# A change to a kernel

A Trainium2 kernel in raw Bass. Each change is traced through the code before it is run; then its result is given, and at the end why.

## The inputs

From the reference program:

~~~python
kernel_name = 'mk_flamingo_gated_d1_seqx_r4_7540d6'
~~~

The reference program's inputs, by name, type and shape:

~~~text
x: float32 [64, 128, 512]
ctx_512: float32 [64, 128, 128]
g_xattn: float32 [1]
g_ffn: float32 [1]
L0_ffn_Wr: float32 [512, 32]
L0_ffn_Wg: float32 [32, 512, 352]
L0_ffn_Wu: float32 [32, 512, 352]
L0_ffn_Wd: float32 [32, 352, 512]
L0_ffn_Wsg: float32 [512, 1408]
L0_ffn_Wsu: float32 [512, 1408]
L0_ffn_Wsd: float32 [1408, 512]
L0_ffn_Wse: float32 [512, 1]
~~~

## The kernel

This version passes the check below. Parts that the changes do not touch are left out, as marked.

~~~python
import concourse.bass as bass
from concourse import mybir
from contextlib import ExitStack
F32 = mybir.dt.float32
F32R = mybir.dt.float32r
U32 = mybir.dt.uint32
I32 = mybir.dt.int32
ALU = mybir.AluOpType
ACT = mybir.ActivationFunctionType
AX = mybir.AxisListType
NB, S, E = 64, 128, 512
NH, NKV, D = 32, 8, 16
G = NH // NKV
KC = E // 128
TOK = NB * S
NE, TOPK, CAP = 32, 4, 64
# ... lines 17 to 19 left out
NC = 4
# ... lines 21 to 23 left out
NPAIR = NE // 2
FEC = [(0, 128), (128, 128), (256, FE - 256)]
def wait(eng, sem, value):
    if not isinstance(value, int) or value > 0:
        eng.wait_ge(sem, value)
def alone(eng, sem):
    eng.sem_inc(sem, 1)
class Count:
    def __init__(self, sem):
        self.sem, self.at, self.base, self.turn = sem, 0, 0, 0
    def inc(self, ins, n=1):
        self.at += n
        ins.then_inc(self.sem, n)
    def value(self):
        return self.base + self.at + self.turn
    def wait(self, eng):
        eng.wait_ge(self.sem, self.value())
class Batch:
# ... lines 42 to 52 left out
        return self.pair + self.off // 2
    @property
    def par(self):
        return self.off % 2
    @property
    def ok(self):
        return not isinstance(self.pair, int) or 0 <= self.n < NB
def build(nc, x, ctx_in, g_xattn, g_ffn, Wr, Wg, Wu, Wd, Wsg, Wsu, Wsd, Wse, out):
    x_t = x
    out_rows = out.rearrange("b s e -> (b s) e")
    xn_dram = nc.dram_tensor("xn_rows", (TOK, E), F32, kind="Internal").ap()
    xT_dram = nc.dram_tensor("xn_cols", (KC, 128, TOK), F32, kind="Internal").ap()
    rw_dram = nc.dram_tensor("route_rows", (TOK, 2 * TOPK), F32, kind="Internal").ap()
    stack = ExitStack()
    with stack:
        def maker(scope):
            def sb(name, shape, dt=F32):
                return scope.enter_context(nc.sbuf_tensor(name, shape, dt))
            def ps(name, shape, dt=F32):
                return scope.enter_context(nc.psum_tensor(name, shape, dt))
            def sem(name):
                return scope.enter_context(nc.semaphore(name))
            return sb, ps, sem
        sb, _, sem = maker(stack)
        ident = sb("ident", [128, 128])
        tanh_x = sb("tanh_x", [128, 1])
        tanh_f = sb("tanh_f", [128, 1])
        slot_idx = sb("slot_idx", [128, NPAIR], U32)
        half_idx = sb("half_idx", [CAP, 2, NPAIR], U32)
        half_tok = sb("half_tok", [CAP, 2, NPAIR], U32)
        half_used = sb("half_used", [CAP, 2, NPAIR])
        gate_s = sb("gate_s", [128, NB])
        routing = stack.enter_context(ExitStack())
        sb, _, _ = maker(routing)
        top_val = sb("top_val", [128, NB * TOPK])
        top_idx = sb("top_idx", [128, NB * TOPK])
        gate_z = sb("gate_z", [128, NB])
        with ExitStack() as scope:
            sb, ps, sem = maker(scope)
            xs = [sb(f"xs{i}", [128, E]) for i in range(2)]
            xres = [sb(f"xres{i}", [128, E]) for i in range(2)]
            kv = [sb(f"kv{i}", [128, NKV * D]) for i in range(2)]
            vals = [sb(f"vals{i}", [128, NKV, 32]) for i in range(2)]
            ks = sb("ks", [128, NKV, 64])
            qraw = [sb(f"qraw{i}", [128, E]) for i in range(2)]
            qs = [sb(f"qs{i}", [128, NC, G, 2, 64]) for i in range(2)]
            qt = [sb(f"qt{i}", [128, NC, G * 128], F32R) for i in range(2)]
            kt = [sb(f"kt{i}", [128, NC, 2 * 128], F32R) for i in range(2)]
            probs = [sb(f"probs{i}", [128, 2 * 512]) for i in range(4)]
            ot_sb = [sb(f"ot_sb{i}", [128, 512]) for i in range(2)]
            o_sb = sb("o_sb", [128, E])
            rec = sb("rec", [128, 16])
            x2 = [sb(f"x2_{i}", [128, E]) for i in range(2)]
            xn = [sb(f"xn_{i}", [128, E]) for i in range(2)]
            xnT = [sb(f"xnT{i}", [128, KC, 128]) for i in range(2)]
            wr = sb("wr", [128, KC, NE + 1])
            negmax = [sb(f"negmax{i}", [128, 8]) for i in range(2)]
            mt = [sb(f"mt{i}", [8, 128], F32R) for i in range(2)]
            st1, st2 = sb("st1", [128, 6]), sb("st2", [128, 6])
            mv1 = [sb(f"mv1_{i}", [128, 2]) for i in range(2)]
            mv2 = [sb(f"mv2_{i}", [128, 2]) for i in range(2)]
            ve1, rs1 = sb("ve1", [128, 1]), sb("rs1", [128, 1])
            ve2, rs2 = sb("ve2", [128, 1]), sb("rs2", [128, 1])
            mhalf = sb("mhalf", [128, 1])
            lg = sb("lg", [128, NE + 1])
            v8 = sb("v8", [128, 8])
            i8 = sb("i8", [128, 8], U32)
            gx, gf = sb("gx", [128, 1]), sb("gf", [128, 1])
            p_max = ps("p_max", [128, 2, 512])
            p_exp = ps("p_exp", [128, 2, 512])
# ... lines 123 to 129 stand in the diff
            v_in = [sem(f"v_in{i}") for i in range(2)]
            mrow_in = [sem(f"mrow_in{i}") for i in range(2)]
            x2_out = [sem(f"x2_out{i}") for i in range(2)]
            xn_out = [sem(f"xn_out{i}") for i in range(2)]
            xnT_out = [sem(f"xnT_out{i}") for i in range(2)]
            wr_in, g_in = sem("wr_in"), sem("g_in")
            spare_d, spare_p, spare_s = sem("spare_d"), sem("spare_p"), sem("spare_s")
            consts, tanh_done = sem("consts"), sem("tanh_done")
            pads, id0 = sem("pads"), sem("id0")
            rs1_done, rs2_done, qraw_done = sem("rs1_done"), sem("rs2_done"), sem("qraw_done")
            top_done, kept = sem("top_done"), sem("kept")
            stat1, stat2 = sem("stat1"), sem("stat2")
            ks_done, qs_done, xn_done = sem("ks_done"), sem("qs_done"), sem("xn_done")
            pool_chain, dve_chain = sem("pool_chain"), sem("dve_chain")
            tq_mm, k_mm, p1_mm, p2_mm = sem("tq_mm"), sem("k_mm"), sem("p1_mm"), sem("p2_mm")
            pv_mm, ot_mm, mt_mm = sem("pv_mm"), sem("ot_mm"), sem("mt_mm")
            xnT_mm, lg_mm = sem("xnT_mm"), sem("lg_mm")
            max_done, exp_done, tq_done = sem("max_done"), sem("exp_done"), sem("tq_done")
            kt_done, pv_done, mt_done = sem("kt_done"), sem("pv_done"), sem("mt_done")
            ot_done, x2_done, xnT_done, lg_done = sem("ot_done"), sem("x2_done"), sem("xnT_done"), sem("lg_done")
            FIRST, LAST = 5, 61
            def iterations(eng, body, count=None):
                for b in range(FIRST):
                    body(Batch((b - 1) // 2, b - 2 * ((b - 1) // 2)))
                start = count.at if count else 0
                with eng.Fori((FIRST - 1) // 2, (LAST - 1) // 2) as pair:
                    if count:
                        count.turn = (pair - (FIRST - 1) // 2) * count.per_turn
                    body(Batch(pair, 1))
                    body(Batch(pair, 2))
                if count:
                    assert count.at - start == count.per_turn, count.at - start
                    count.turn = 0
                    count.at = start + count.per_turn * ((LAST - FIRST) // 2)
                for b in range(LAST, NB + 4):
                    body(Batch((b - 1) // 2, b - 2 * ((b - 1) // 2)))
            block = scope.enter_context(nc.Block())
            @block.sync
            def _(sp):
                sp.dma_start(wr[:, :, 0:NE], Wr.rearrange("(k p) e -> p k e", p=128)).then_inc(wr_in, 16)
                sp.dma_start(wr[:, :, NE:NE + 1], Wse.rearrange("(k p) e -> p k e", p=128),
                             allow_slow_non_contiguous=True).then_inc(wr_in, 16)
                sp.dma_start(gx[:, :], g_xattn.rearrange("(a n) -> a n", a=1).to_broadcast([128, 1])).then_inc(g_in, 16)
                sp.dma_start(gf[:, :], g_ffn.rearrange("(a n) -> a n", a=1).to_broadcast([128, 1])).then_inc(g_in, 16)
                def load_in(b):
                    wait(sp, qraw_done, b.n - 1)
                    sp.dma_start(xs[b.par][:, :], x_t[b.n]).then_inc(x_in[b.par], 16)
                    wait(sp, ks_done, b.n - 1)
                    sp.dma_start(kv[b.par][:, :], ctx_in[b.n]).then_inc(kv_in[b.par], 16)
                def body(B):
                    if isinstance(B.n, int) and B.n == 0:
                        load_in(B)
                        load_in(B + 1)
                        load_in(B + 2)
                    for c in range(NC):
                        m = (B - 1, 3) if c == 0 else (B, c - 1)
                        if m[0].ok:
                            b, cc = m
                            wait(sp, mt_done, 4 * b.n + cc + 1)
                            for g2 in range(2):
                                sp.dma_start(qt[b.par][64 * g2:64 * g2 + 1, cc, :].bitcast(F32),
                                             mt[cc % 2][4 * g2:4 * g2 + 4, :].bitcast(F32)).then_inc(mrow_in[cc % 2], 16)
                        if c == 0:
                            if (B - 1).ok:
                                wait(sp, x2_done, (B - 1).n - 1)
                                sp.dma_start(xres[(B - 1).par][:, :], x_t[(B - 1).n]).then_inc(xres_in[(B - 1).par], 16)
                            if (B - 3).ok:
                                b = B - 3
                                wait(sp, xn_done, b.n + 1)
                                sp.dma_start(xn_dram[bass.ts(b.n, 128), :], xn[b.par][:, :]).then_inc(xn_out[b.par], 16)
                        if c == 1:
                            if (B + 3).ok:
                                load_in(B + 3)
                            if B.ok:
# ... lines 204 to 206 left out
                                sp.dma_start(vals[B.par][:, :, 0:D], ctx_in[B.n].rearrange("t (g d) -> t g d", d=D)).then_inc(v_in[B.par], 16)
                            if (B - 3).ok:
                                b = B - 3
                                wait(sp, xnT_done, b.n + 1)
                                alone(sp, spare_s)
                                sp.dma_start(xT_dram[:, :, bass.ts(b.n, 128)].rearrange("k p t -> p k t"), xnT[b.par][:, :, :]).then_inc(xnT_out[b.par], 16)
                        if c == 2 and (B - 2).ok:
                            b = B - 2
                            wait(sp, x2_done, b.n + 1)
                            sp.dma_start(out_rows[bass.ts(b.n, 128), :], x2[b.par][:, :]).then_inc(x2_out[b.par], 16)
                iterations(sp, body)
                for s in (x2_out, xn_out, xnT_out):
                    for i in range(2):
                        sp.wait_ge(s[i], 16 * (NB // 2))
            @block.gpsimd
            def _(pool):
                nc.gpsimd.memset(ident[:, :], 0.0).then_inc(id0, 1)
                pool.wait_ge(id0, 1)
                nc.gpsimd.affine_select(out=ident[:, :], in_=ident[:, :], compare_op=ALU.not_equal, fill=1.0, base=0,
                                        pattern=[[-1, 128]], channel_multiplier=1).then_inc(consts, 1)
                nc.gpsimd.memset(mhalf[:, :], -0.5).then_inc(id0, 1)
                pool.wait_ge(id0, 2)
                pool.wait_ge(pads, 8)
                chain = Count(pool_chain)
                def inverse_root(b, stat, mv, ve, rs, used, done):
                    pool.wait_ge(stat, b.n + 1)
                    alone(pool, spare_p)
                    chain.inc(nc.gpsimd.tensor_scalar(ve[:, :], mv[b.par][:, 1:2], EPS, None, ALU.add))
                    chain.wait(pool)
                    wait(pool, used, b.n)
                    alone(pool, spare_p)
                    nc.gpsimd.tensor_tensor(rs[:, :], ve[:, :], mhalf[:, :], ALU.pow).then_inc(done, 1)
                def k_stacks(b):
                    pool.wait_ge(kv_in[b.par], 16 * (b.half + 1))
                    wait(pool, k_mm, b.n)
                    alone(pool, spare_p)
                    kin = kv[b.par][:, :].rearrange("p (g d) -> p g d", d=D)
                    nc.gpsimd.tensor_scalar(ks[:, :, 16:32].bitcast(F32R), kin, 1.0, 0.0, ALU.mult, ALU.add)
                    chain.inc(nc.gpsimd.tensor_scalar(ks[:, :, 48:64].bitcast(F32R), kin, 1.0, 0.0, ALU.mult, ALU.add))
                    chain.wait(pool)
                    nc.gpsimd.tensor_tensor(ks[:, :, 32:48], kin, ks[:, :, 16:32], ALU.subtract).then_inc(ks_done, 1)
                def q_stacks(b):
                    pool.wait_ge(qraw_done, b.n + 1)
                    wait(pool, tq_mm, 4 * (b.n - 1))
                    alone(pool, spare_p)
                    def stack(part, g2):
                        return qs[b.par][:, :, :, g2, 16 * part:16 * part + 16]
                    def heads(g2):
                        return qraw[b.par][:, :].rearrange("p (c g i d) -> p c g i d", g=2, i=G, d=D)[:, :, g2, :, :]
                    for part in (1, 2):
                        for g2 in range(2):
                            last = nc.gpsimd.tensor_scalar(stack(part, g2).bitcast(F32R), heads(g2), 1.0, 0.0, ALU.mult, ALU.add)
                    chain.inc(last)
                    chain.wait(pool)
                    for g2 in range(2):
                        last = nc.gpsimd.tensor_tensor(stack(3, g2), heads(g2), stack(1, g2), ALU.subtract)
                    last.then_inc(qs_done, 1)
                def body(B):
                    if isinstance(B.n, int) and B.n == 0:
                        inverse_root(B, stat1, mv1, ve1, rs1, qraw_done, rs1_done)
                        k_stacks(B)
                        q_stacks(B)
                        inverse_root(B + 1, stat1, mv1, ve1, rs1, qraw_done, rs1_done)
                    if (B + 1).ok:
                        k_stacks(B + 1)
                        q_stacks(B + 1)
                    if (B + 2).ok:
                        inverse_root(B + 2, stat1, mv1, ve1, rs1, qraw_done, rs1_done)
                    if (B - 2).ok:
                        inverse_root(B - 2, stat2, mv2, ve2, rs2, xn_done, rs2_done)
                    b = B - 4
                    if b.ok:
                        pool.wait_ge(top_done, b.n + 1)
                        alone(pool, spare_p)
                        nc.gpsimd.tensor_copy(top_val[:, bass.ts(b.n, TOPK)], v8[:, 0:TOPK])
                        nc.gpsimd.tensor_copy(gate_z[:, bass.ts(b.n, 1)], lg[:, NE:NE + 1])
                        nc.gpsimd.tensor_copy(top_idx[:, bass.ts(b.n, TOPK)], i8[:, 0:TOPK]).then_inc(kept, 1)
                chain.per_turn = 2 * (1 + 1 + 1 + 1)
                iterations(pool, body, chain)
            @block.scalar
            def _(act):
                act.wait_ge(g_in, 32)
                nc.scalar.activation(tanh_x[:, :], gx[:, :], ACT.Tanh).then_inc(tanh_done, 1)
                nc.scalar.activation(tanh_f[:, :], gf[:, :], ACT.Tanh).then_inc(tanh_done, 1)
                act.wait_ge(pads, 8)
# ... lines 292 to 299 stand in the diff
                    wait(act, p2_mm, 4 * (b.n - 2) + c + 1)
                    nc.scalar.activation(qt[b.par][:, c, :], p_tq[:, :], ACT.Copy).then_inc(tq_done, 1)
                def pv_evac(b, s):
                    act.wait_ge(pv_mm, 2 * b.n + s + 1)
                    wait(act, ot_mm, 2 * (b.n - 1) + s + 1)
                    nc.scalar.activation(ot_sb[s][:, :], p_pv[:, :], ACT.Copy).then_inc(pv_done, 1)
                def body(B):
                    if isinstance(B.n, int) and B.n == 0:
                        k_evac(B)
                        q_evac(B, 0)
                    for c in range(NC):
                        b = B - 1
                        if b.ok:
                            act.wait_ge(p2_mm, 4 * b.n + c + 1)
# ... lines 314 to 325 stand in the diff
                            pv_evac(B - 1, 0)
                        if c == 3 and (B + 1).ok:
                            k_evac(B + 1)
                        if c < 3 and B.ok:
                            q_evac(B, c + 1)
                        if c == 3 and (B + 1).ok:
                            q_evac(B + 1, 0)
                        b, cc = (B - 1, 3) if c == 0 else (B, c - 1)
# ... lines 334 to 340 stand in the diff
                for i in range(2):
                    nc.vector.memset(vals[i][:, :, 16:32], 0.0).then_inc(pads, 1)
                dve.wait_ge(pads, 2)
                for i in range(2):
                    nc.vector.memset(vals[i][:, :, 16:17], 1.0).then_inc(pads, 1)
                for i in range(2):
                    nc.vector.memset(qs[i][:, :, :, :, 0:16], 0.0).then_inc(pads, 1)
                nc.vector.memset(kt[0][:, :, :].bitcast(F32), 0.0)
                nc.vector.memset(kt[1][:, :, :].bitcast(F32), 0.0).then_inc(pads, 1)
                nc.vector.memset(ks[:, :, 0:16], 0.0).then_inc(dve_chain, 1)
                chain = Count(dve_chain)
                chain.at = 1
                chain.wait(dve)
                nc.vector.memset(ks[:, :, 0:1], 1.0).then_inc(pads, 1)
                dve.wait_ge(consts, 1)
                dve.wait_ge(tanh_done, 2)
                def stats(b, source, st, mv, done):
                    chain.inc(nc.vector.bn_stats(st[:, :], source))
                    chain.wait(dve)
                    alone(dve, spare_d)
                    nc.vector.bn_aggr(mv[b.par][:, :], st[:, :]).then_inc(done, 1)
                def stats_x(b):
                    dve.wait_ge(x_in[b.par], 16 * (b.half + 1))
                    stats(b, xs[b.par][:, :], st1, mv1, stat1)
                def layer_norm(b, source, mv, rs, ready, target, done):
                    dve.wait_ge(ready, b.n + 1)
                    nc.vector.tensor_scalar(target[b.par][:, :], source[b.par][:, :], mv[b.par][:, 0:1], rs[:, 0:1],
                                            ALU.subtract, ALU.mult).then_inc(done, 1)
                def norm_x(b):
                    wait(dve, qs_done, b.n - 1)
                    layer_norm(b, xs, mv1, rs1, rs1_done, qraw, qraw_done)
                def normalise(b, s):
                    dve.wait_ge(ot_mm, 2 * b.n + s + 1)
                    v = p_ot[:, :].rearrange("p (i q r) -> p i q r", i=G, q=4)
                    chain.inc(nc.vector.reciprocal(rec[:, :].rearrange("p (i q) -> p i q", i=G), v[:, :, :, D]))
                    chain.wait(dve)
                    if s == 0:
                        wait(dve, x2_done, b.n)
                    ov = o_sb[:, 256 * s:256 * s + 256].rearrange("p (q i d) -> p i q d", q=4, i=G)
                    rv = rec[:, :].rearrange("p (i q) -> p i q", i=G).unsqueeze(3).to_broadcast([128, G, 4, D])
                    nc.vector.tensor_tensor(ov, v[:, :, :, 0:D], rv, ALU.mult).then_inc(ot_done, 1)
                def body(B):
                    if isinstance(B.n, int) and B.n == 0:
                        stats_x(B)
# ... lines 385 to 395 stand in the diff
                            nc.vector.tensor_reduce(negmax[c % 2][:, :].rearrange("p (g i) -> p i g", i=G),
                                                    p_max[:, :, :].rearrange("p a (h g t) -> p (a h) g t", g=2, t=128),
                                                    AX.X, ALU.max, negate=True).then_inc(max_done, 1)
                        if c == 0:
                            if (B + 1).ok:
# ... lines 401 to 416 stand in the diff
                            dve.wait_ge(xres_in[b.par], 16 * (b.half + 1))
                            wait(dve, x2_out[b.par], 16 * b.half)
                            nc.vector.scalar_tensor_tensor(x2[b.par][:, :], o_sb[:, :], tanh_x[:, 0:1], xres[b.par][:, :],
# ... lines 420 to 432 stand in the diff
            def _(pe):
                pe.wait_ge(consts, 1)
                pe.wait_ge(wr_in, 32)
                pe.wait_ge(pads, 8)
# ... lines 437 to 445 stand in the diff
                    wait(pe, tq_done, 4 * b.n + c)
                    for i in range(G):
                        last = tr(p_tq[:, 128 * i:128 * i + 128], qs[b.par][:, c, i, :, :].rearrange("p g r -> p (g r)"), ident[:, :])
                    last.then_inc(tq_mm, 1)
                def pv(b, s):
                    pe.wait_ge(exp_done, 4 * b.n + 2 * s + 2)
# ... lines 452 to 457 stand in the diff
                                  probs[2 * s + q // 2][:, 512 * (q % 2):512 * (q % 2) + 512], start=True, stop=True)
                    last.then_inc(pv_mm, 1)
# ... lines 460 to 465 stand in the diff
                def body(B):
                    if isinstance(B.n, int) and B.n == 0:
                        k_cols(B)
                        q_cols(B, 0)
                    for c in range(NC):
                        b = B - 1
                        if b.ok:
                            pe.wait_ge(mrow_in[c % 2], 32 * (2 * b.n + c // 2 + 1))
                            wait(pe, exp_done, 4 * b.n + c)
                            for g2 in range(2):
# ... lines 476 to 507 stand in the diff
                        if c == 3 and (B + 1).ok:
                            q_cols(B + 1, 0)
                        if B.ok:
                            pe.wait_ge(tq_done, 4 * B.n + c + 1)
                            pe.wait_ge(kt_done, B.n + 1)
                            wait(pe, max_done, 4 * B.n + c)
                            for i in range(G):
                                last = mm(p_max[:, i // 2, 256 * (i % 2):256 * (i % 2) + 256], qt[B.par][:, c, 128 * i:128 * i + 128],
                                          kt[B.par][:, c, :], start=True, stop=True)
                            last.then_inc(p1_mm, 1)
                        b, cc = (B - 1, 3) if c == 0 else (B, c - 1)
# ... lines 519 to 529 stand in the diff
            sb, ps, sem = maker(scope)
            WORK = 2048
            chosen = sb("chosen", [128, NB, NE])
            eq = sb("eq", [128, NB, NE])
            iota_e = sb("iota_e", [128, NE])
            key_of = sb("key_of", [128, WORK])
            keys = sb("keys", [128, WORK])
            first = sb("first", [128, CAP])
            merge = sb("merge", [NE, 4 * CAP])
            firsts = sb("firsts", [NE, CAP])
            toks = sb("toks", [NE, CAP])
            halves = sb("halves", [CAP, 2, NPAIR])
            dv = sb("dv", [128, NB, TOPK])
            wsum, wrec = sb("wsum", [128, NB]), sb("wrec", [128, NB])
            route = sb("route", [128, NB, 2 * TOPK])
            zc, ez, ez1, sg = sb("zc", [128, NB]), sb("ez", [128, NB]), sb("ez1", [128, NB]), sb("sg", [128, NB])
            p_key = ps("p_key", [128, 4, 512])
            p_tok = ps("p_tok", [128, 512])
            chosen_done = sem("chosen_done")
            iota_done, key_mm, tok_mm, toks_done = sem("iota_done"), sem("key_mm"), sem("tok_mm"), sem("toks_done")
            dv_done, ew_done, route_done, route_out, seq = sem("dv_done"), sem("ew_done"), sem("route_done"), sem("route_out"), sem("r_seq")
            block = scope.enter_context(nc.Block())
            @block.gpsimd
            def _(pool):
                nc.gpsimd.iota(iota_e[:, :], pattern=[[1, NE]], base=0, channel_multiplier=0,
                               allow_small_or_imprecise_dtypes=True).then_inc(iota_done, 1)
                pool.wait_ge(iota_done, 1)
                for q in range(4):
                    nc.gpsimd.iota(key_of[32 * q:32 * q + 32, :], pattern=[[-4 * S, NB // 4], [-1, S]], base=TOK - S * q,
                                   channel_multiplier=0, allow_small_or_imprecise_dtypes=True).then_inc(iota_done, 1)
            @block.tensor
            def _(pe):
                pe.wait_ge(chosen_done, 1)
                for b in range(NB // 4):
                    last = nc.tensor.transpose(p_key[:, b // 4, 128 * (b % 4):128 * (b % 4) + 128],
                                               chosen[:, 4 * b:4 * b + 4, :].rearrange("p q e -> p (q e)"), ident[:, :])
                last.then_inc(key_mm, 1)
                pe.wait_ge(toks_done, 1)
                nc.tensor.transpose(p_tok[0:CAP, 0:NE], toks[:, :], ident[0:NE, 0:NE]).then_inc(tok_mm, 1)
            @block.scalar
            def _(act):
                act.wait_ge(dv_done, 1)
                nc.scalar.activation(route[:, :, TOPK:2 * TOPK], dv[:, :, :], ACT.Exp).then_inc(ew_done, 1)
                nc.scalar.activation(ez[:, :], zc[:, :], ACT.Exp, scale=-1.0).then_inc(ew_done, 1)
            @block.vector
            def _(dve):
                chain = Count(seq)
                def link(ins):
                    chain.inc(ins)
                    chain.wait(dve)
                dve.wait_ge(iota_done, 1)
                ti = top_idx[:, :].rearrange("p (b k) -> p b k", k=TOPK)
                for k in range(TOPK):
                    target = chosen if k == 0 else eq
                    link(nc.vector.tensor_tensor(target[:, :, :], iota_e[:, :].unsqueeze(1).to_broadcast([128, NB, NE]),
                                                 ti[:, :, k:k + 1].to_broadcast([128, NB, NE]), ALU.is_equal))
                    if k:
                        link(nc.vector.tensor_tensor(chosen[:, :, :], chosen[:, :, :], eq[:, :, :], ALU.add))
                dve.drain()
                dve.sem_inc(chosen_done, 1)
                nc.vector.tensor_scalar(zc[:, :], gate_z[:, :], -87.0, None, ALU.max)
                tv = top_val[:, :].rearrange("p (b k) -> p b k", k=TOPK)
                nc.vector.tensor_tensor(dv[:, :, :], tv, tv[:, :, 0:1].to_broadcast([128, NB, TOPK]), ALU.subtract).then_inc(dv_done, 1)
                nc.vector.tensor_copy(route[:, :, 0:TOPK], top_idx[:, :].rearrange("p (b k) -> p b k", k=TOPK))
                dve.wait_ge(ew_done, 2)
                link(nc.vector.tensor_reduce(wsum[:, :], route[:, :, TOPK:2 * TOPK], AX.X, ALU.add))
                link(nc.vector.reciprocal(wrec[:, :], wsum[:, :]))
                nc.vector.tensor_tensor(route[:, :, TOPK:2 * TOPK], route[:, :, TOPK:2 * TOPK],
                                        wrec[:, :].unsqueeze(2).to_broadcast([128, NB, TOPK]), ALU.mult).then_inc(route_done, 1)
                link(nc.vector.tensor_scalar(ez1[:, :], ez[:, :], 1.0, None, ALU.add))
                link(nc.vector.reciprocal(sg[:, :], ez1[:, :]))
# ... lines 601 to 608 left out
                for q in range(4):
                    chain.inc(nc.vector.tensor_copy(merge[:, CAP * q:CAP * q + CAP], first[32 * q:32 * q + 32, :]))
                chain.wait(dve)
# ... lines 612 to 617 left out
                pt = p_tok[0:CAP, 0:NE].rearrange("c (i h) -> c h i", h=2)
# ... lines 619 to 630 left out
        with ExitStack() as scope:
            sb, ps, sem = maker(scope)
            wgu_h = sb("wgu_h", [128, 2, KC, FS], F32R)
            wgu_l = sb("wgu_l", [128, 2, KC, FS], F32R)
            wd_h = sb("wd_h", [128, FC, E], F32R)
            wd_l = sb("wd_l", [128, FC, E], F32R)
            xraw = sb("xraw", [128, KC, TILE])
            xh = sb("xh", [128, KC, TILE], F32R)
            xl = sb("xl", [128, KC, TILE], F32R)
# ... lines 640 to 643 left out
            ew = sb("ew", [128, 2 * 2 * KC * FE])
            egu = ew[:, :].rearrange("p (h w k f) -> p h w k f", h=2, w=2, k=KC)
            edn = ew[:, 0:2 * 3 * E].rearrange("p (h c n) -> p h c n", h=2, c=3)
            xe = sb("xe", [128, E])
            xeT = sb("xeT", [128, KC, 128])
# ... lines 649 to 656 left out
            rwg = sb("rwg", [CAP, NE, 2 * TOPK])
            gidx = [sb(f"gidx{i}", [CAP, 1], U32) for i in range(4)]
            e_of = sb("e_of", [CAP, NE])
            weq = ehT[0:CAP, 0, :].rearrange("p (e k) -> p e k", k=TOPK)
            w_slot = sb("w_slot", [CAP, 2, NPAIR])
            acc = ps("acc", [128, TB, 512])
            p_g, p_u = ps("p_g", [128, 512]), ps("p_u", [128, 512])
            p_x, p_y = ps("p_x", [128, 512]), ps("p_y", [128, 512])
# ... lines 665 to 680 left out
            for w, src in enumerate((Wsg, Wsu)):
                for k in range(KC):
# ... lines 683 to 692 left out
            def _(sp):
# ... lines 694 to 708 left out
                def body(i, last):
                    if not last:
                        sp.wait_ge(xlo_done, KC * i + KC)
# ... lines 712 to 724 left out
                    alone(sp, spare_s2)
# ... lines 726 to 729 left out
            def _(pool):
                nc.gpsimd.memset(eo[:, :], 0.0).then_inc(eo_zero, 1)
                nc.gpsimd.iota(e_of[:, :], pattern=[[1, NE]], base=0, channel_multiplier=0,
                               allow_small_or_imprecise_dtypes=True).then_inc(eof_set, 1)
                for e in range(NE):
# ... lines 735 to 741 left out
                with pool.Fori(0, NT) as i:
                    pool.wait_ge(xeT_mm, i)
                    pool.wait_ge(eo_done, 2 * i)
                    alone(pool, spare_p2)
# ... lines 746 to 750 left out
                    alone(pool, spare_p2)
# ... lines 752 to 754 left out
                    alone(pool, spare_p2)
                    for h in range(2):
# ... lines 757 to 760 left out
                        alone(pool, spare_p2)
# ... lines 762 to 765 left out
                        alone(pool, spare_p2)
            @block.scalar
            def _(act):
                for j in range(NP):
                    act.wait_ge(wraw_in[j % 4], 16 * (j // 4 + 1))
                    nc.scalar.activation(pieces[j][2], staged(j), ACT.Copy).then_inc(whi_done, 1)
                def split_x(i):
                    act.wait_ge(xraw_in, 16 * (i + 1))
                    wait(act, u_mm, FC * i)
                    for k in range(KC):
                        nc.scalar.activation(xh[:, k, :], xraw[:, k, :], ACT.Copy).then_inc(xhi_done, 1)
                split_x(0)
                def body(i, last):
                    for f in range(FC):
# ... lines 780 to 782 left out
                        if f == 0:
                            act.wait_ge(xeT_mm, i + 1)
                            nc.scalar.activation(xeT[:, :, :].rearrange("p k t -> p (k t)"), p_x[:, :], ACT.Copy).then_inc(xeT_done, 1)
# ... lines 786 to 788 left out
                        if f == 3:
                            act.wait_ge(ehT_mm, i + 1)
                            nc.scalar.activation(ehT[:, 0:2, :], p_y[:, 0:256].rearrange("p (c t) -> p c t", c=2), ACT.Copy)
                            nc.scalar.activation(ehT[0:FE - 256, 2, :], p_y[0:FE - 256, 256:384], ACT.Copy).then_inc(ehT_done, 1)
# ... lines 793 to 798 left out
            def _(dve):
# ... lines 800 to 802 left out
                def split_x(i):
                    for k in range(KC):
                        dve.wait_ge(xhi_done, KC * i + k + 1)
                        nc.vector.tensor_tensor(xl[:, k, :], xraw[:, k, :], xh[:, k, :].bitcast(F32), ALU.subtract).then_inc(xlo_done, 1)
                split_x(0)
                for r in range(4):
                    dve.wait_ge(rw_in[r], 16 * (NE // 4))
                dve.wait_ge(eof_set, 1)
                chain = Count(wchain)
                def link(ins):
                    chain.inc(ins)
                    chain.wait(dve)
                link(nc.vector.tensor_tensor(weq[:, :, :], rwg[:, :, 0:TOPK], e_of[:, :].unsqueeze(2).to_broadcast([CAP, NE, TOPK]), ALU.is_equal))
# ... lines 816 to 857 left out
            def _(pe):
                mm, tr = nc.tensor.matmul, nc.tensor.transpose
                def down(i, f):
# ... lines 861 to 863 left out
                    for j in range(TB):
                        t = slice(128 * j, 128 * j + 128)
                        a, b = hr(hh, f), hr(hl, f)
                        mm(acc[:, j, :], a[:, t], wd_h[:, f, :], start=(f == 0), stop=False)
                        mm(acc[:, j, :], a[:, t], wd_l[:, f, :], start=False, stop=False)
                        last = mm(acc[:, j, :], b[:, t], wd_h[:, f, :], start=False, stop=(f == FC - 1))
                    last.then_inc(dn_mm, 1)
                pe.wait_ge(wlo_done, NP)
                def body(i):
                    for f in range(FC):
                        cols = slice(128 * f, 128 * f + 128)
                        for w, bank, done, free in ((0, p_g, g_mm, silu_done), (1, p_u, u_mm, h_done)):
                            wait(pe, free, FC * i + f)
                            for k in range(KC):
                                if f == 0 and w == 0:
                                    pe.wait_ge(xlo_done, KC * i + k + 1)
                                mm(bank[:, :], wgu_h[:, w, k, cols], xh[:, k, :], start=(k == 0), stop=False)
                                mm(bank[:, :], wgu_h[:, w, k, cols], xl[:, k, :], start=False, stop=False)
                                last = mm(bank[:, :], wgu_l[:, w, k, cols], xh[:, k, :], start=False, stop=(k == KC - 1))
                            last.then_inc(done, 1)
                        if f == 0:
                            pe.wait_ge(xe_in, 16 * (i + 1))
                            wait(pe, y_done, i)
                            for k in range(KC):
                                last = tr(p_x[:, 128 * k:128 * k + 128], xe[:, 128 * k:128 * k + 128], ident[:, :])
                            last.then_inc(xeT_mm, 1)
                        if f == 1:
                            pe.wait_ge(xeT_done, i + 1)
                            pe.wait_ge(egu_in, 64 * (i + 1))
                            for w, bank, done in ((0, p_y, eg_mm), (1, p_x, eu_mm)):
                                for k in range(KC):
                                    for h in range(2):
                                        last = mm(bank[CAP * h:CAP * h + CAP, 0:FE], xeT[:, k, CAP * h:CAP * h + CAP], egu[:, h, w, k, :],
                                                  start=(k == 0), stop=(k == KC - 1))
                                last.then_inc(done, 1)
                        if f == 3:
                            pe.wait_ge(eh_done, i + 1)
                            for c, (a, n) in enumerate(FEC):
                                last = tr(p_y[0:n, 128 * c:128 * c + 128], eh[:, a:a + n], ident[:, :])
                            last.then_inc(ehT_mm, 1)
                        if f == 5:
                            pe.wait_ge(ehT_done, i + 1)
                            pe.wait_ge(edn_in, 64 * (i + 1))
                            for c, (a, n) in enumerate(FEC):
                                for h in range(2):
                                    last = mm(p_x[CAP * h:CAP * h + CAP, :], ehT[0:n, c, CAP * h:CAP * h + CAP], edn[0:n, h, c, :],
# ... lines 910 to 920 left out
_OUTS = [((NB, S, E), 'float32')]
# ... lines 922 to 939 left out
~~~

## The check

Each version is built for the chip and then run in the instruction-level simulator with its race detector on. The run must end, and the outputs must be finite and agree with the reference within bounds. A version can fail by a data race, a semaphore race, a deadlock, NaN or inf, wrong values, a read of memory that it has not written, or a refusal by the build. The simulator fills memory that was never written with NaN and refuses most reads of bytes that still belong to an earlier tile. The race detector takes semaphore waits and drains, with what follows from them, as order. Queue order serves between TensorE's matmuls and transposes, except in the row-tile case below; on another engine it does not order a compute instruction's write after an earlier compute instruction's read, whatever the distance. It also counts as data races, when nothing orders them, two engines on one PSUM bank and 32-partition quadrant, reads included; two matmuls from different row tiles of one tiling mode into one bank and quadrant; and two Pool instructions in which different Q7 cores both read or both write the same 16 partitions, the cores being counted from each operand's start partition. A wait on an engine's compute instruction covers its earlier compute instructions. Most reads of SBUF or PSUM bytes last written under another tensor's name are refused, padding included.

## Change 1, to the kernel above

~~~diff
--- before.py
+++ after.py
@@ -123,7 +123,7 @@
             p_tq = ps("p_tq", [128, 512])
             p_pv = ps("p_pv", [128, 512])
             p_ot = ps("p_ot", [128, 512])
-            p_ms = ps("p_ms", [128, 512])
+            p_mt = ps("p_mt", [8, 128])
             x_in = [sem(f"x_in{i}") for i in range(2)]
             kv_in = [sem(f"kv_in{i}") for i in range(2)]
             xres_in = [sem(f"xres_in{i}") for i in range(2)]
@@ -292,8 +292,8 @@
                 def k_evac(b):
                     act.wait_ge(k_mm, b.n + 1)
                     wait(act, p2_mm, 4 * (b.n - 1))
-                    nc.scalar.activation(kt[b.par][0:64, :, 0:128], p_ms[0:64, :].rearrange("p (c t) -> p c t", c=NC), ACT.Copy)
-                    nc.scalar.activation(kt[b.par][64:128, :, 128:256], p_ms[64:128, :].rearrange("p (c t) -> p c t", c=NC),
+                    nc.scalar.activation(kt[b.par][0:64, :, 0:128], p_pv[0:64, :].rearrange("p (c t) -> p c t", c=NC), ACT.Copy)
+                    nc.scalar.activation(kt[b.par][64:128, :, 128:256], p_pv[64:128, :].rearrange("p (c t) -> p c t", c=NC),
                                          ACT.Copy).then_inc(kt_done, 1)
                 def q_evac(b, c):
                     act.wait_ge(tq_mm, 4 * b.n + c + 1)
@@ -314,12 +314,12 @@
                             wait(act, pv_mm, 2 * (b.n - 1) + c // 2 + 1)
                             nc.scalar.activation(probs[c][:, :], p_exp[:, :, :].rearrange("p a b -> p (a b)"), ACT.Exp,
                                                  scale=float(D) ** -0.5).then_inc(exp_done, 1)
-                        if c == 2 and (B - 3).ok:
+                        if c == 1 and (B - 3).ok:
                             b = B - 3
                             act.wait_ge(xnT_mm, b.n + 1)
                             wait(act, xnT_out[b.par], 16 * b.half)
                             wait(act, lg_mm, b.n - 1)
-                            nc.scalar.activation(xnT[b.par][:, :, :].rearrange("p k t -> p (k t)"), p_ot[:, :], ACT.Copy).then_inc(xnT_done, 1)
+                            nc.scalar.activation(xnT[b.par][:, :, :].rearrange("p k t -> p (k t)"), p_pv[:, :], ACT.Copy).then_inc(xnT_done, 1)
                         if c == 0 and (B - 2).ok:
                             pv_evac(B - 2, 1)
                         if c == 2 and (B - 1).ok:
@@ -334,7 +334,7 @@
                         if b.ok:
                             act.wait_ge(mt_mm, 4 * b.n + cc + 1)
                             wait(act, mrow_in[cc % 2], 32 * (2 * b.n + cc // 2))
-                            nc.scalar.activation(mt[cc % 2][:, :], p_ms[0:8, 0:128], ACT.Copy).then_inc(mt_done, 1)
+                            nc.scalar.activation(mt[cc % 2][:, :], p_mt[:, :], ACT.Copy).then_inc(mt_done, 1)
                 iterations(act, body)
             @block.vector
             def _(dve):
@@ -385,11 +385,15 @@
                         norm_x(B)
                         stats_x(B + 1)
                     for c in range(NC):
-                        if c == 1 and (B - 4).ok:
+                        if c == 2 and (B - 4).ok:
                             b = B - 4
                             dve.wait_ge(lg_mm, b.n + 1)
                             wait(dve, kept, b.n)
-                            nc.vector.tensor_copy(lg[:, :], p_ms[:, 0:NE + 1]).then_inc(lg_done, 1)
+                            nc.vector.tensor_copy(lg[:, :], p_ot[:, 0:NE + 1]).then_inc(lg_done, 1)
+                        if c == 1 and (B - 2).ok:
+                            normalise(B - 2, 1)
+                        if c == 3 and (B - 1).ok:
+                            normalise(B - 1, 0)
                         if B.ok:
                             dve.wait_ge(p1_mm, 4 * B.n + c + 1)
                             wait(dve, mt_mm, 4 * B.n + c - 1)
@@ -401,16 +405,6 @@
                                 norm_x(B + 1)
                             if (B + 2).ok:
                                 stats_x(B + 2)
-                        if c == 1 and (B - 2).ok:
-                            normalise(B - 2, 1)
-                        if c == 1 and (B - 4).ok:
-                            b = B - 4
-                            dve.wait_ge(lg_done, b.n + 1)
-                            alone(dve, spare_d)
-                            chain.inc(nc.vector.max(v8[:, :], lg[:, 0:NE]))
-                            chain.wait(dve)
-                            alone(dve, spare_d)
-                            nc.vector.max_index(i8[:, :], v8[:, :], lg[:, 0:NE]).then_inc(top_done, 1)
                         if c == 2 and (B - 2).ok:
                             b = B - 2
                             dve.wait_ge(ot_done, 2 * b.n + 2)
@@ -420,13 +414,19 @@
                                                            ALU.mult, ALU.add).then_inc(x2_done, 1)
                             dve.wait_ge(x2_done, b.n + 1)
                             stats(b, x2[b.par][:, :], st2, mv2, stat2)
-                        if c == 3 and (B - 1).ok:
-                            normalise(B - 1, 0)
                         if c == 3 and (B - 2).ok:
                             b = B - 2
                             wait(dve, xnT_mm, b.n - 1)
                             wait(dve, xn_out[b.par], 16 * b.half)
                             layer_norm(b, x2, mv2, rs2, rs2_done, xn, xn_done)
+                        if c == 3 and (B - 4).ok:
+                            b = B - 4
+                            dve.wait_ge(lg_done, b.n + 1)
+                            alone(dve, spare_d)
+                            chain.inc(nc.vector.max(v8[:, :], lg[:, 0:NE]))
+                            chain.wait(dve)
+                            alone(dve, spare_d)
+                            nc.vector.max_index(i8[:, :], v8[:, :], lg[:, 0:NE]).then_inc(top_done, 1)
                 chain.per_turn = 2 * (1 + 1 + 1 + 1 + 1)
                 iterations(dve, body, chain)
             @block.tensor
@@ -437,9 +437,9 @@
                 mm, tr = nc.tensor.matmul, nc.tensor.transpose
                 def k_cols(b):
                     pe.wait_ge(ks_done, b.n + 1)
-                    wait(pe, mt_done, 4 * b.n - 2)
+                    wait(pe, pv_done, 2 * b.n - 3)
                     for c in range(NC):
-                        last = tr(p_ms[:, 128 * c:128 * c + 128], ks[:, 2 * c:2 * c + 2, :].rearrange("p g r -> p (g r)"), ident[:, :])
+                        last = tr(p_pv[:, 128 * c:128 * c + 128], ks[:, 2 * c:2 * c + 2, :].rearrange("p g r -> p (g r)"), ident[:, :])
                     last.then_inc(k_mm, 1)
                 def q_cols(b, c):
                     pe.wait_ge(qs_done, b.n + 1)
@@ -452,6 +452,10 @@
                     if s == 0:
                         pe.wait_ge(v_in[b.par], 16 * (b.half + 1))
                     wait(pe, pv_done, 2 * b.n + s)
+                    if s == 1 and (b + 2).ok:
+                        pe.wait_ge(kt_done, b.n + 3)
+                    if s == 0 and (b - 2).ok:
+                        pe.wait_ge(xnT_done, b.n - 1)
                     for q in range(4):
                         g = 4 * s + q
                         last = mm(p_pv[32 * q:32 * q + 32, :], vals[b.par][:, g, :],
@@ -460,6 +464,8 @@
                 def o_cols(b, s):
                     pe.wait_ge(pv_done, 2 * b.n + s + 1)
                     wait(pe, ot_done, 2 * b.n + s)
+                    if s == 0 and (b - 3).ok:
+                        pe.wait_ge(lg_done, b.n - 2)
                     for i in range(G):
                         last = tr(p_ot[:, 128 * i:128 * i + 128], ot_sb[s][:, 128 * i:128 * i + 128], ident[:, :])
                     last.then_inc(ot_mm, 1)
@@ -476,32 +482,30 @@
                                 last = mm(p_exp[:, g2, :], kt[b.par][:, c, 128 * g2:128 * g2 + 128], qt[b.par][:, c, :],
                                           start=True, stop=True)
                             last.then_inc(p2_mm, 1)
-                        if c == 2 and (B - 3).ok:
+                        if c == 1 and (B - 3).ok:
                             b = B - 3
                             pe.wait_ge(xn_done, b.n + 1)
-                            pe.wait_ge(ot_done, 2 * b.n + (4 if (b + 1).ok else 2))
+                            pe.wait_ge(pv_done, 2 * b.n + (4 if (b + 1).ok else 2))
                             for k in range(KC):
-                                last = tr(p_ot[:, 128 * k:128 * k + 128], xn[b.par][:, 128 * k:128 * k + 128], ident[:, :])
+                                last = tr(p_pv[:, 128 * k:128 * k + 128], xn[b.par][:, 128 * k:128 * k + 128], ident[:, :])
                             last.then_inc(xnT_mm, 1)
                         if c == 3 and (B + 1).ok:
                             k_cols(B + 1)
-                        if c == 1 and (B - 4).ok:
+                        if c == 2 and (B - 1).ok:
+                            pv(B - 1, 0)
+                        if c == 2 and (B - 4).ok:
                             b = B - 4
                             pe.wait_ge(xnT_done, b.n + 1)
-                            pe.wait_ge(mt_done, 4 * B.n if (B - 1).ok else 4 * NB)
+                            pe.wait_ge(ot_done, 2 * b.n + 6 if (b + 2).ok else 2 * NB)
                             wait(pe, lg_done, b.n)
                             for k in range(KC):
-                                last = mm(p_ms[:, 0:NE + 1], xnT[b.par][:, k, :], wr[:, k, :], start=(k == 0), stop=(k == KC - 1))
+                                last = mm(p_ot[:, 0:NE + 1], xnT[b.par][:, k, :], wr[:, k, :], start=(k == 0), stop=(k == KC - 1))
                             last.then_inc(lg_mm, 1)
                         if c == 0 and (B - 2).ok:
                             pv(B - 2, 1)
-                        if c == 2 and (B - 1).ok:
-                            pv(B - 1, 0)
                         if c == 1 and (B - 2).ok:
                             o_cols(B - 2, 1)
                         if c == 3 and (B - 1).ok:
-                            if (B - 3).ok:
-                                pe.wait_ge(xnT_done, (B - 3).n + 1)
                             o_cols(B - 1, 0)
                         if c < 3 and B.ok:
                             q_cols(B, c + 1)
@@ -519,11 +523,7 @@
                         if b.ok:
                             pe.wait_ge(max_done, 4 * b.n + cc + 1)
                             wait(pe, mt_done, 4 * b.n + cc)
-                            if cc == 2 and (b + 1).ok:
-                                pe.wait_ge(kt_done, b.n + 2)
-                            if cc == 0:
-                                wait(pe, lg_done, b.n - 3)
-                            last = tr(p_ms[0:8, 0:128], negmax[cc % 2][:, :], ident[:, :])
+                            last = tr(p_mt[:, :], negmax[cc % 2][:, :], ident[:, :])
                             last.then_inc(mt_mm, 1)
                 iterations(pe, body)
         with ExitStack() as scope:
~~~

### Trace

1. Hunks in order.
- PSUM: `p_ms` [128,512] becomes `p_mt` [8,128]; still eight banks with `p_max`, `p_exp`, `p_tq`, `p_pv`, `p_ot`.
- ScalarE `k_evac` reads `p_pv`.
- ScalarE xnT copy moves from c==2 to c==1 and reads `p_pv` in place of `p_ot`.
- ScalarE mt copy reads `p_mt`.
- VectorE lg copy moves to c==2 and reads `p_ot`; both `normalise` calls move ahead of the max reduction; the `max`/`max_index` block moves to c==3.
- TensorE `k_cols` writes `p_pv`, waiting on `pv_done`; `pv` gains waits on `kt_done` and `xnT_done`; `o_cols` gains a wait on `lg_done`.
- TensorE xnT transposes move to c==1 into `p_pv`, waiting on `pv_done`; the lg matmuls move to c==2 into `p_ot`, waiting on `ot_done`.
- TensorE mt transposes write `p_mt`; their `kt_done` and `lg_done` waits go.

2. Operands. `p_mt[:, :]` is an 8-partition fp32 output of a [128,8] transpose, using the same shapes as the old slice. ScalarE reading PSUM and TensorE writing it are legal. `p_mt` is written by `tr(p_mt[:, :], ...)` before `act.wait_ge(mt_mm, ...)` lets the copy read it. Its rewrite waits `wait(pe, mt_done, 4 * b.n + cc)`, so each value is out first. The bank has one user at a time.

3. `p_pv` in a middle trip, B=20, on TensorE: c0 `pv(18,1)`, c1 xnT(17), c2 `pv(19,0)`, c3 `k_cols(21)`.
- `pv(18,1)`: kt(20) was put there at B=19 c3; `pe.wait_ge(kt_done, b.n + 3)` asks 21, so kt(20) is out.
- xnT(17): `pv_done` ≥ 2·17+4 = 38, which is the second half of batch 18. Covered.
- `pv(19,0)`: `pe.wait_ge(xnT_done, b.n - 1)` asks 18, so xnT(17) is out.
- `k_cols(21)`: `pv_done` ≥ 39, so `pv(19,0)` is out.
Each new write follows the evacuation just before it.

4. `p_pv` in the first trips. `k_cols(0)` runs before the c loop of B=0. `k_cols(1)` at B=0 c3 asks `pv_done` ≥ -1, which `wait` skips. Can it overwrite kt(0) unread? p1 at B=0 c0 did `pe.wait_ge(kt_done, B.n + 1)`, value 1, earlier on the same queue, so no. `pv(0,0)` at B=1 c2 has no kt wait, but p1 at B=1 c0 asked `kt_done` ≥ 2. `k_cols(2)` asks `pv_done` ≥ 1. `pv(0,1)` at B=2 c0 asks `kt_done` ≥ 3. xnT(0) at B=3 c1 asks `pv_done` ≥ 4. The start holds.

5. `p_pv` in the last trips, where neighbours vanish.
- B=64: c0 `pv(62,1)`, `pv_done` ≥ 125; c1 xnT(61), `pv_done` ≥ 126; c2 `pv(63,0)`, `xnT_done` ≥ 62, so xnT(61) is out; c3 has no `k_cols`.
- B=65: c0 `pv(63,1)`, `pv_done` ≥ 127; c1 xnT(62), `pv_done` ≥ 128; at c2 there is no `pv(64,0)`.
- B=66: c1 xnT(63): `xn_done` ≥ 64, and since `(b + 1).ok` is false, `pv_done` ≥ 128.
Question: what makes xnT(63) follow the ScalarE read of xnT(62), that is `xnT_done` ≥ 63? In the middle the `pv(B-1,0)` wait did this; here that call does not exist.

6. The TensorE queue between xnT(62) and xnT(63): `o_cols(63,1)` asks `pv_done` ≥ 128 and `ot_done` ≥ 127; lg(61) at B=65 c2 asks `xnT_done` ≥ 62, `ot_done` ≥ 128 and `lg_done` ≥ 61. None gives 63. lg(62), which asks `xnT_done` ≥ 63, is now at B=66 c2, after xnT(63). In the old order lg(62) stood at c==1 and xnT(63) at c==2, so that wait came first.

7. Is there an indirect path?
- `pv_done` 128 comes from `pv_evac(63,1)` at ScalarE B=65 c0; the read of xnT(62) is at c1, after it, so a wait on 128 does not cover it.
- `xn_done` 64 comes from VectorE B=65 c3. Its waits are `xnT_mm` ≥ 62, `xn_out[1]` ≥ 496 (the store of xn(61)) and `rs2_done` 64. That traces to `stat2` 64, x2(63), `ot_done` 128, `ot_mm` 128 and `pv_done` 128 again.
- VectorE's lg copy of 61 rests on lg(61), which needed `xnT_done` 62 only.
- Pool does `inverse_root(63)` before its `top_done` wait for 61, and no chain there reaches 63.
- SP's `wait(sp, xnT_done, b.n + 1)` for 62 is at B=65 c1; the xn(61) store was issued at B=64 c0.
No path carries `xnT_done` 63. The ScalarE copy of xnT(62) also waits on `xnT_out[0]` and `lg_mm`, so it may be late. TensorE's write and ScalarE's read share all four quadrants of the `p_pv` bank. The PSUM page of the Trainium skill says the hardware neither arbitrates nor stalls there, and asks for a semaphore by bank and quadrant. This is an unordered pair.

8. `p_ot`. At B=20: `o_cols(18,1)` c1, lg(16) c2 with `ot_done` ≥ 38 (both halves of 18), `o_cols(19,0)` c3 with `lg_done` ≥ 17. At the end lg(62) asks `ot_done` ≥ 128 and `lg_done` ≥ 62, and lg(63) asks `lg_done` ≥ 63. This bank is covered to the last trip.

9. Deadlock. `normalise(B-2,1)` ahead of max(B,1) needs `o_cols` at TensorE c1, before p1(B,1); its evacuation is at ScalarE c0. The lg copy at c2 needs lg at TensorE c2, whose `ot_done` comes from VectorE c1. `normalise(B-1,0)` at c3 needs `lg_done` from c2. `top_done` at c3 follows xn(B-2), and Pool serves rs2 before waiting for it. No cycle appears. VectorE's counted links per trip remain five (stats twice, two reciprocals, one max), matching `chain.per_turn`.

10. Weighing. The start, the loop and `p_ot` hold. The fault is at the tail: xnT(63) into `p_pv` against the unread xnT(62), a PSUM access pair without order. It does not depend on values, and a detector that uses semaphore order should report it even where timing is kind. The forecast is a data race.

Verdict before the run: it fails with a data race (chance of passing: 8 in 100).

### Result

The version failed with a data race.

~~~text
PsumBankConflict: PSUM bank conflict (core 0): PE WRITE(p_pv) and the earlier Activation READ(p_pv) both use PSUM bank 5, partitions 0-31, and nothing orders them: the earlier instruction is Activation instruction #1089 and engine PE is only synchronized with Activation instructions through #1088.
Prior Instruction I-1449 : ACT Activation wait:S[lg_mm]>=61 out=[dt.float32@xnT0_set:[[512, 128], [1, 512]]] in=[dt.float32@p_pv_set:[[512, 128], [1, 512]], 0, 1, 0] func=ActivationFunctionType.Copy  update:S[xnT_done]++1
Current Instruction I-3421 :  PE Matmult wait:S[pv_done]>=128 out=[dt.float32@p_pv_set:[[512, 128], [1, 128]]] in=[dt.float32@ident_set:[[128, 128], [1, 128]], dt.float32@xn_1_set:[[512, 128], [1, 128]]] start_tensor_calc=True stop_tensor_calc=True is_transpose=True tile_size=(128, 128) tile_position=(0, 0) 
~~~

## Trying a fix

Steps 5 to 7 found it: PE I-3421 is xnT(63), reading `xn_1` after `pv_done` ≥ 128; Activation #1089 (I-1449, `lg_mm` ≥ 61) is the `p_pv` read of xnT(62). The transposes need `xnT_done` ≥ `b.n`, here 63, whether or not a `pv` call stands between.

~~~diff
--- before.py
+++ after.py
@@ -487,4 +487,5 @@
                             pe.wait_ge(xn_done, b.n + 1)
                             pe.wait_ge(pv_done, 2 * b.n + (4 if (b + 1).ok else 2))
+                            wait(pe, xnT_done, b.n)
                             for k in range(KC):
                                 last = tr(p_pv[:, 128 * k:128 * k + 128], xn[b.par][:, 128 * k:128 * k + 128], ident[:, :])
~~~

The count `b.n` covers copies of batches 0 to `b.n` - 1, so xnT(63) follows the read of xnT(62). In earlier trips `pv(B-1, 0)` already asked for the same count, so no cycle arises: the copy of 62 needs only `lg_mm` ≥ 61, issued at B=65. At 0 the helper skips the wait. No semaphore or buffer is added. The remaining risk is a fault hidden in the last trips or a later scope; `p_ot` and `p_mt` look covered. Chance of passing: 90 in 100.

The patched version passed the check.

The pass confirms that the added wait closes the reported pair and that no hidden race or deadlock showed in the simulator; the patched version was not run on a chip. The patch cures the fault. In middle trips `pv(B - 1, 0)` had asked for the same count one trip before, so there it adds no order, and it gives up no part of the change. The copy of 62 does not need only `lg_mm` ≥ 61, as was written before the run: it also waits for `xnT_mm` ≥ 63, from the transposes of batch 62 at `B` = 65, and for `xnT_out[0]` ≥ 496, from the store of batch 60, and `lg_mm` 61 comes from the matmuls of batch 60 at `B` = 64. All of these are ahead of xnT(63), so there is still no cycle. The printed code shows no other place to mend.

## Why change 1 failed

The rule that decides the case is that two engines on one PSUM bank and quadrant need order between them; it comes from the check and from the PSUM page of the Trainium skill. Before the change, lg(62) at `c` = 1 of `B` = 66 asked `xnT_done` ≥ 63 ahead of the transposes at `c` = 2, and so protected them.

A chip would be exposed too: by that page hardware does not arbitrate and a collision spoils reads. The write could also replace batch 62's data before it is copied.

The trace in hindsight. The forecast was right, and by the real cause. Steps 5 to 7 decided it, and they hold. The sums recounted agree: 38 and 39 in step 3, 125 to 128 in step 5, 496 in step 7, five links in step 9. The pass of the patched version settles, for the simulator, the doubts closed in steps 4, 8 and 9 about the start, `p_ot` and deadlock. No second fault was named.

To carry over. When a PSUM bank is shared between pipeline stages and reuse is ordered by a wait inside another stage's call, check the drain trips where that call is skipped, and check which waits a moved block used to supply to the block it now follows.
